# Interleaving score matmuls with the key and value projections in the context phase, splitting the row-maximum reads to match, and deepening the attention pipeline's ring and lag

A Trainium2 kernel in raw Bass, reviewed for correctness before it was run.

## The reference

~~~python
import numpy as np
import jax
import jax.numpy as jnp
def _softmax(x, axis=-1):
    return jax.nn.softmax(x, axis=axis)
def _gelu(x):
    return jax.nn.gelu(x, approximate=True)
def _silu(x):
    return jax.nn.silu(x)
def _sigmoid(x):
    return jax.nn.sigmoid(x)
def _layernorm(x, axis=-1, eps=1e-05):
    m = jnp.mean(x, axis=axis, keepdims=True)
    v = jnp.var(x, axis=axis, keepdims=True)
    return (x - m) / jnp.sqrt(v + eps)
def _scatter_add(tgt, idx, src, axis=0):
    return tgt.at[idx].add(src)
def _segment_sum(src, seg, n):
    return jax.ops.segment_sum(src, seg, n)
kernel_name = 'mk_perceiver_d1_seqx_r2_65d88d'
def setup_inputs(seed: int=0):
    np.random.seed(seed)
    _w = jnp.asarray
    def _rec_inputs():
        import jax
        import jax.numpy as jnp
        _rk = jax.random.key(seed)
        x = -0.0002928 + 1 * jax.random.normal(jax.random.fold_in(_rk, 1), (1, 512, 512), jnp.float32)
        _lenS = 512 - jax.random.randint(jax.random.fold_in(_rk, 7), (1,), 0, max(1, 512 // 4) + 1, jnp.int32)
        _lenS2 = 8192 - jax.random.randint(jax.random.fold_in(_rk, 8), (1,), 0, max(1, 8192 // 4) + 1, jnp.int32)
        _ctx_1024P = jax.random.normal(jax.random.fold_in(_rk, 11), (1, 16, 512), jnp.float32)
        _ctx_1024c = jax.random.dirichlet(jax.random.fold_in(_rk, 511), 0.3 * jnp.ones((16,), jnp.float32), (1, 8192))
        _ctx_1024t = jnp.einsum('bsk,bkd->bsd', _ctx_1024c, _ctx_1024P)
        _ctx_1024t = _ctx_1024t * jax.lax.rsqrt(jnp.mean(jnp.square(_ctx_1024t)) + 1e-12) * 0.953939
        ctx_1024 = -1.39393e-06 + 0.999914 * (_ctx_1024t + 0.3 * jax.random.normal(jax.random.fold_in(_rk, 611), (1, 8192, 512), jnp.float32))
        return (x, ctx_1024)
    x, ctx_1024 = _rec_inputs()
    def _L0_xattn_setup():
        import jax, jax.numpy as jnp
        import numpy as np
        EMB = 512
        DM = 64
        NH = 16
        key = jax.random.key(seed)
        ks = jax.random.split(key, 11)
        bs, slen = (2, 1024)
        s = 1.0 / np.sqrt(EMB)
        inp = {'Q': jax.random.normal(ks[0], (bs, slen, EMB), jnp.float32), 'K': jax.random.normal(ks[1], (bs, slen, EMB), jnp.float32), 'V': jax.random.normal(ks[2], (bs, slen, EMB), jnp.float32), 'Wq': jax.random.normal(ks[3], (EMB, DM * NH), jnp.float32) * s, 'bq': jnp.zeros((DM * NH,), jnp.float32), 'Wk': jax.random.normal(ks[4], (EMB, DM * NH), jnp.float32) * s, 'bk': jnp.zeros((DM * NH,), jnp.float32), 'Wv': jax.random.normal(ks[5], (EMB, DM * NH), jnp.float32) * s, 'bv': jnp.zeros((DM * NH,), jnp.float32), 'Wo': jax.random.normal(ks[6], (DM * NH, EMB), jnp.float32) * (1.0 / np.sqrt(DM * NH)), 'bo': jnp.zeros((EMB,), jnp.float32)}
        return inp
    _L0_xattn_all = _L0_xattn_setup()
    _L0_xattn_in = {k: v for k, v in _L0_xattn_all.items() if k in ('Wq', 'bq', 'Wk', 'bk', 'Wv', 'bv', 'Wo', 'bo')}
    del _L0_xattn_all
    def _L0_attn_setup():
        import jax, jax.numpy as jnp
        import numpy as np
        EPS = 1e-06
        D_MODEL = 512
        D_STATE = 16
        D_CONV = 4
        BATCH = 2
        SEQ = 1024
        D_INNER = 2 * D_MODEL
        DT_RANK = D_MODEL // 16
        D_FF = 4 * D_MODEL
        def rmsnorm(x, w):
            return x * w * jax.lax.rsqrt(jnp.mean(x * x, axis=-1, keepdims=True) + EPS)
        def _ssm(h, in_proj_w, conv_w, conv_b, x_proj_w, dt_proj_w, dt_proj_b, A_log, D, out_proj_w):
            d_inner, d_state = A_log.shape
            dt_rank = dt_proj_w.shape[1]
            d_conv = conv_w.shape[-1]
            bsz = h.shape[0]
            xz = jnp.einsum('bld,ed->ble', h, in_proj_w)
            xin, z = jnp.split(xz, 2, axis=-1)
            xc = jnp.swapaxes(xin, 1, 2)
            xc = jax.lax.conv_general_dilated(xc, conv_w, (1,), [(d_conv - 1, 0)], feature_group_count=d_inner)
            xin = jax.nn.silu(jnp.swapaxes(xc + conv_b[:, None], 1, 2))
            x_dbl = jnp.einsum('bld,ed->ble', xin, x_proj_w)
            dt, Bm, Cm = jnp.split(x_dbl, [dt_rank, dt_rank + d_state], axis=-1)
            delta = jax.nn.softplus(jnp.einsum('blr,dr->bld', dt, dt_proj_w) + dt_proj_b)
            A = -jnp.exp(A_log)
            def step(hstate, t):
                delta_t, B_t, C_t, x_t = t
                dA = jnp.exp(delta_t[..., None] * A)
                dBx = (delta_t * x_t)[..., None] * B_t[:, None, :]
                hstate = dA * hstate + dBx
                y = jnp.einsum('bdn,bn->bd', hstate, C_t)
                return (hstate, y)
            tm = lambda a: jnp.swapaxes(a, 0, 1)
            h0 = jnp.zeros((bsz, d_inner, d_state), h.dtype)
            _, ys = jax.lax.scan(step, h0, (tm(delta), tm(Bm), tm(Cm), tm(xin)))
            y = jnp.swapaxes(ys, 0, 1) + xin * D
            return jnp.einsum('bld,ed->ble', y * jax.nn.silu(z), out_proj_w)
        key = jax.random.key(seed)
        ks = jax.random.split(key, 12)
        s = lambda k, shape, scale=0.02: jax.random.normal(k, shape, jnp.float32) * scale
        A_log = jnp.log(jnp.broadcast_to(jnp.arange(1, D_STATE + 1, dtype=jnp.float32), (D_INNER, D_STATE)))
        return {'x': jax.random.normal(ks[0], (BATCH, SEQ, D_MODEL), jnp.float32), 'norm1_w': jnp.ones((D_MODEL,), jnp.float32), 'norm2_w': jnp.ones((D_MODEL,), jnp.float32), 'in_proj_w': s(ks[1], (2 * D_INNER, D_MODEL)), 'conv_w': s(ks[2], (D_INNER, 1, D_CONV), 0.2), 'conv_b': jnp.zeros((D_INNER,), jnp.float32), 'x_proj_w': s(ks[3], (DT_RANK + 2 * D_STATE, D_INNER)), 'dt_proj_w': s(ks[4], (D_INNER, DT_RANK), 0.1), 'dt_proj_b': jax.random.uniform(ks[5], (D_INNER,), jnp.float32, -4.0, -3.0), 'A_log': A_log, 'D': jnp.ones((D_INNER,), jnp.float32), 'out_proj_w': s(ks[6], (D_MODEL, D_INNER)), 'w1': s(ks[7], (D_FF, D_MODEL)), 'w3': s(ks[8], (D_FF, D_MODEL)), 'w2': s(ks[9], (D_MODEL, D_FF))}
    _L0_attn_all = _L0_attn_setup()
    _L0_attn_in = {k: v for k, v in _L0_attn_all.items() if k in ('norm1_w', 'norm2_w', 'in_proj_w', 'conv_w', 'conv_b', 'x_proj_w', 'dt_proj_w', 'dt_proj_b', 'A_log', 'D', 'out_proj_w', 'w1', 'w3', 'w2')}
    del _L0_attn_all
    def _L0_ffn_setup():
        import jax, jax.numpy as jnp
        import numpy as np
        D_MODEL = 512
        N_EXPERTS = 16
        TOP_K = 2
        EXPERT_DIM = 512
        SHARED_DIM = 1024
        B, T = (2, 512)
        key = jax.random.key(seed)
        ks = jax.random.split(key, 7)
        std = 0.02
        return {'x': jax.random.normal(ks[0], (B, T, D_MODEL), dtype=jnp.float32), 'router_w': jax.random.normal(ks[1], (N_EXPERTS, D_MODEL), dtype=jnp.float32) * std, 'gate_up_w': jax.random.normal(ks[2], (N_EXPERTS, D_MODEL, 2 * EXPERT_DIM), dtype=jnp.float32) * std, 'down_w': jax.random.normal(ks[3], (N_EXPERTS, EXPERT_DIM, D_MODEL), dtype=jnp.float32) * std, 'shared_gate_w': jax.random.normal(ks[4], (SHARED_DIM, D_MODEL), dtype=jnp.float32) * std, 'shared_up_w': jax.random.normal(ks[5], (SHARED_DIM, D_MODEL), dtype=jnp.float32) * std, 'shared_down_w': jax.random.normal(ks[6], (D_MODEL, SHARED_DIM), dtype=jnp.float32) * std}
    _L0_ffn_all = _L0_ffn_setup()
    _L0_ffn_in = {k: v for k, v in _L0_ffn_all.items() if k in ('router_w', 'gate_up_w', 'down_w', 'shared_gate_w', 'shared_up_w', 'shared_down_w')}
    del _L0_ffn_all
    return {'x': x, 'ctx_1024': ctx_1024, 'L0_xattn_Wq': _L0_xattn_in['Wq'], 'L0_xattn_bq': _L0_xattn_in['bq'], 'L0_xattn_Wk': _L0_xattn_in['Wk'], 'L0_xattn_bk': _L0_xattn_in['bk'], 'L0_xattn_Wv': _L0_xattn_in['Wv'], 'L0_xattn_bv': _L0_xattn_in['bv'], 'L0_xattn_Wo': _L0_xattn_in['Wo'], 'L0_xattn_bo': _L0_xattn_in['bo'], 'L0_attn_norm1_w': _L0_attn_in['norm1_w'], 'L0_attn_norm2_w': _L0_attn_in['norm2_w'], 'L0_attn_in_proj_w': _L0_attn_in['in_proj_w'], 'L0_attn_conv_w': _L0_attn_in['conv_w'], 'L0_attn_conv_b': _L0_attn_in['conv_b'], 'L0_attn_x_proj_w': _L0_attn_in['x_proj_w'], 'L0_attn_dt_proj_w': _L0_attn_in['dt_proj_w'], 'L0_attn_dt_proj_b': _L0_attn_in['dt_proj_b'], 'L0_attn_A_log': _L0_attn_in['A_log'], 'L0_attn_D': _L0_attn_in['D'], 'L0_attn_out_proj_w': _L0_attn_in['out_proj_w'], 'L0_attn_w1': _L0_attn_in['w1'], 'L0_attn_w3': _L0_attn_in['w3'], 'L0_attn_w2': _L0_attn_in['w2'], 'L0_ffn_router_w': _L0_ffn_in['router_w'], 'L0_ffn_gate_up_w': _L0_ffn_in['gate_up_w'], 'L0_ffn_down_w': _L0_ffn_in['down_w'], 'L0_ffn_shared_gate_w': _L0_ffn_in['shared_gate_w'], 'L0_ffn_shared_up_w': _L0_ffn_in['shared_up_w'], 'L0_ffn_shared_down_w': _L0_ffn_in['shared_down_w']}
def reference(x, ctx_1024, L0_xattn_Wq, L0_xattn_bq, L0_xattn_Wk, L0_xattn_bk, L0_xattn_Wv, L0_xattn_bv, L0_xattn_Wo, L0_xattn_bo, L0_attn_norm1_w, L0_attn_norm2_w, L0_attn_in_proj_w, L0_attn_conv_w, L0_attn_conv_b, L0_attn_x_proj_w, L0_attn_dt_proj_w, L0_attn_dt_proj_b, L0_attn_A_log, L0_attn_D, L0_attn_out_proj_w, L0_attn_w1, L0_attn_w3, L0_attn_w2, L0_ffn_router_w, L0_ffn_gate_up_w, L0_ffn_down_w, L0_ffn_shared_gate_w, L0_ffn_shared_up_w, L0_ffn_shared_down_w):
    import jax
    import jax.numpy as jnp
    def _L0_xattn_ref(Q, K, V, Wq, bq, Wk, bk, Wv, bv, Wo, bo):
        import jax, jax.numpy as jnp
        import numpy as np
        EMB = 512
        DM = 64
        NH = 16
        bs, q_len, _ = Q.shape
        kv_len = K.shape[1]
        scale = 1.0 / np.sqrt(DM)
        q = (scale * (Q @ Wq + bq)).reshape(bs, q_len, NH, DM)
        k = (K @ Wk + bk).reshape(bs, kv_len, NH, DM)
        v = (V @ Wv + bv).reshape(bs, kv_len, NH, DM)
        qk = jnp.einsum('nlhd,nshd->nhls', q, k)
        a = jax.nn.softmax(qk, axis=-1)
        o = jnp.einsum('nhls,nshd->nlhd', a, v).reshape(bs, q_len, NH * DM)
        return o @ Wo + bo
    def _L0_attn_ref(x, norm1_w, norm2_w, in_proj_w, conv_w, conv_b, x_proj_w, dt_proj_w, dt_proj_b, A_log, D, out_proj_w, w1, w3, w2):
        import jax, jax.numpy as jnp
        import numpy as np
        EPS = 1e-06
        D_MODEL = 512
        D_STATE = 16
        D_CONV = 4
        BATCH = 2
        SEQ = 1024
        D_INNER = 2 * D_MODEL
        DT_RANK = D_MODEL // 16
        D_FF = 4 * D_MODEL
        def rmsnorm(x, w):
            return x * w * jax.lax.rsqrt(jnp.mean(x * x, axis=-1, keepdims=True) + EPS)
        def _ssm(h, in_proj_w, conv_w, conv_b, x_proj_w, dt_proj_w, dt_proj_b, A_log, D, out_proj_w):
            d_inner, d_state = A_log.shape
            dt_rank = dt_proj_w.shape[1]
            d_conv = conv_w.shape[-1]
            bsz = h.shape[0]
            xz = jnp.einsum('bld,ed->ble', h, in_proj_w)
            xin, z = jnp.split(xz, 2, axis=-1)
            xc = jnp.swapaxes(xin, 1, 2)
            xc = jax.lax.conv_general_dilated(xc, conv_w, (1,), [(d_conv - 1, 0)], feature_group_count=d_inner)
            xin = jax.nn.silu(jnp.swapaxes(xc + conv_b[:, None], 1, 2))
            x_dbl = jnp.einsum('bld,ed->ble', xin, x_proj_w)
            dt, Bm, Cm = jnp.split(x_dbl, [dt_rank, dt_rank + d_state], axis=-1)
            delta = jax.nn.softplus(jnp.einsum('blr,dr->bld', dt, dt_proj_w) + dt_proj_b)
            A = -jnp.exp(A_log)
            def step(hstate, t):
                delta_t, B_t, C_t, x_t = t
                dA = jnp.exp(delta_t[..., None] * A)
                dBx = (delta_t * x_t)[..., None] * B_t[:, None, :]
                hstate = dA * hstate + dBx
                y = jnp.einsum('bdn,bn->bd', hstate, C_t)
                return (hstate, y)
            tm = lambda a: jnp.swapaxes(a, 0, 1)
            h0 = jnp.zeros((bsz, d_inner, d_state), h.dtype)
            _, ys = jax.lax.scan(step, h0, (tm(delta), tm(Bm), tm(Cm), tm(xin)))
            y = jnp.swapaxes(ys, 0, 1) + xin * D
            return jnp.einsum('bld,ed->ble', y * jax.nn.silu(z), out_proj_w)
        x = x + _ssm(rmsnorm(x, norm1_w), in_proj_w, conv_w, conv_b, x_proj_w, dt_proj_w, dt_proj_b, A_log, D, out_proj_w)
        h = rmsnorm(x, norm2_w)
        mlp = jnp.einsum('blf,df->bld', jax.nn.silu(jnp.einsum('bld,fd->blf', h, w1)) * jnp.einsum('bld,fd->blf', h, w3), w2)
        return x + mlp
    def _L0_ffn_ref(x, router_w, gate_up_w, down_w, shared_gate_w, shared_up_w, shared_down_w):
        import jax, jax.numpy as jnp
        import numpy as np
        D_MODEL = 512
        N_EXPERTS = 16
        TOP_K = 2
        EXPERT_DIM = 512
        SHARED_DIM = 1024
        B, T = (2, 512)
        Bb, Tt, C = x.shape
        N = Bb * Tt
        E = gate_up_w.shape[0]
        logits = jnp.einsum('btc,ec->bte', x, router_w)
        top_vals, top_idx = jax.lax.top_k(logits, TOP_K)
        gates = jax.nn.sigmoid(top_vals)
        xf = x.reshape(N, C)
        sel = top_idx.reshape(N, TOP_K)
        gw = gates.reshape(N, TOP_K)
        w_full = jnp.zeros((N, E), dtype=x.dtype).at[jnp.arange(N)[:, None], sel].add(gw)
        gu = jnp.einsum('nc,ech->neh', xf, gate_up_w)
        gate, up = jnp.split(gu, 2, axis=-1)
        h = jax.nn.silu(gate) * up
        out_all = jnp.einsum('neh,ehc->nec', h, down_w)
        moe = jnp.einsum('ne,nec->nc', w_full, out_all).reshape(Bb, Tt, C)
        sg = jnp.einsum('btc,sc->bts', x, shared_gate_w)
        su = jnp.einsum('btc,sc->bts', x, shared_up_w)
        shared = jnp.einsum('bts,cs->btc', jax.nn.silu(sg) * su, shared_down_w)
        return moe + shared
    x = x + _L0_xattn_ref(_layernorm(x, axis=-1), ctx_1024, ctx_1024, L0_xattn_Wq, L0_xattn_bq, L0_xattn_Wk, L0_xattn_bk, L0_xattn_Wv, L0_xattn_bv, L0_xattn_Wo, L0_xattn_bo)
    x = x + _L0_attn_ref(_layernorm(x, axis=-1), L0_attn_norm1_w, L0_attn_norm2_w, L0_attn_in_proj_w, L0_attn_conv_w, L0_attn_conv_b, L0_attn_x_proj_w, L0_attn_dt_proj_w, L0_attn_dt_proj_b, L0_attn_A_log, L0_attn_D, L0_attn_out_proj_w, L0_attn_w1, L0_attn_w3, L0_attn_w2)
    x = x + _L0_ffn_ref(_layernorm(x, axis=-1), L0_ffn_router_w, L0_ffn_gate_up_w, L0_ffn_down_w, L0_ffn_shared_gate_w, L0_ffn_shared_up_w, L0_ffn_shared_down_w)
    return x
_drawn_inputs = setup_inputs
def setup_inputs(seed=0):
    import zlib
    import numpy as np
    out = dict(_drawn_inputs(seed))
    spreads = {'L0_xattn_bq': (0.0, 0.1),
     'L0_xattn_bk': (0.0, 0.1),
     'L0_xattn_bv': (0.0, 0.1),
     'L0_xattn_bo': (0.0, 0.1),
     'L0_attn_norm1_w': (1.0, 0.2),
     'L0_attn_norm2_w': (1.0, 0.2),
     'L0_attn_conv_b': (0.0, 0.1),
     'L0_attn_D': (1.0, 0.2)}
    factors = {}
    for name, (base, spread) in spreads.items():
        noise = np.random.default_rng([zlib.crc32(name.encode()), seed]).standard_normal(out[name].shape)
        drawn = base * np.exp(spread * noise) if base else spread * noise
        out[name] = jnp.asarray(drawn.astype(out[name].dtype))
    for name, factor in factors.items():
        out[name] = (out[name] * factor).astype(out[name].dtype)
    return out
~~~

## The kernel before

This version passed the check below.

Parts that the change does not touch are left out, as marked.

~~~python
import math
import numpy as np
import concourse.bass as bass
from concourse import mybir
from contextlib import ExitStack
F32 = mybir.dt.float32
F16 = mybir.dt.float16
ALU = mybir.AluOpType
ACT = mybir.ActivationFunctionType
AX = mybir.AxisListType
P = 128
T = 512
D = 512
TT = T // P
DC = D // P
SA = 16.0
SW = 256.0
class Chain:
    def __init__(self, eng, sem):
        self.eng, self.sem, self.n = eng, sem, 0
    def inc(self, ins):
        self.n += 1
        return ins.then_inc(self.sem, 1)
    def wait(self):
        self.eng.wait_ge(self.sem, self.n)
# ... lines 26 to 28 left out
class Space:
# ... lines 30 to 36 left out
    def sb(self, name, shape, dt=F32):
        return self.ctx.enter_context(self.nc.sbuf_tensor(f"{self.prefix}_{name}", shape, dt))
    def ps(self, name, shape, dt=F32):
        return self.ctx.enter_context(self.nc.psum_tensor(f"{self.prefix}_{name}", shape, dt))
    def sem(self, name):
        self.sems.append(self.nc.alloc_semaphore(f"{self.prefix}_{name}"))
        return self.sems[-1]
def identity(nc, pool, tile, made):
    nc.gpsimd.memset(tile[:, :], 0.0).then_inc(made, 1)
# ... lines 46 to 48 left out
NH = 16
DH = 64
S = 8192
CK = 512
NCK = S // CK
PAIRS = NH // 2
KT = S // P
WC = 2048
WT = 2 * (NCK - 2)
def latent_queries(nc, keep, x, wq, bq, wk, wv, q_dram):
    with ExitStack() as ctx:
        m = Space(nc, ctx, "lq")
        N = NH * DH
# ... lines 62 to 81 left out
        halves = [(w, slice(h * N // 2, (h + 1) * N // 2)) for w in range(3) for h in range(2)]
        his = (wh, keep.wkh, keep.wvh)
        los = (wl, keep.wkl, keep.wvl)
        @block.sync
        def _(sp):
            sp.dma_start(xs[:, :, :], x.rearrange("(t p) d -> p t d", p=P)).then_inc(x_in, 16)
            for n, (w, cols) in enumerate(halves):
                if n >= 3:
                    sp.wait_ge(wl_ready, n - 2)
                src = (wq, wk, wv)[w].rearrange("(c p) n -> p c n", p=P)
                sp.dma_start(wf[n % 3][:, :, :], src[:, :, cols]).then_inc(w_in[n % 3], 16)
                if n == 1:
                    sp.dma_start(bqc[:, :], bq).then_inc(b_in, 16)
# ... lines 95 to 107 left out
        def _(act):
            def split(n):
                w, cols = halves[n]
                act.wait_ge(w_in[n % 3], 16 * (n // 3 + 1))
                nc.scalar.activation(his[w][:, :, cols], wf[n % 3][:, :, :], ACT.Copy, scale=SW).then_inc(wh_ready, 1)
            split(0)
            act.wait_ge(var_ready, 1)
# ... lines 115 to 121 left out
            for j in range(PAIRS):
# ... lines 123 to 131 left out
                nc.scalar.activation(qh[:, j, :], qf[:, j % 4, :], ACT.Copy).then_inc(qh_ready, 1)
                if j % 2 and j < 6:
                    split(3 + j // 2)
        @block.vector
        def _(dve):
            own = Chain(dve, own_dve)
            def split(n):
                w, cols = halves[n]
                dve.wait_ge(wh_ready, n + 1)
                nc.vector.scalar_tensor_tensor(los[w][:, :, cols], wf[n % 3][:, :, :], SW, his[w][:, :, cols],
                                               ALU.mult, ALU.subtract).then_inc(wl_ready, 1)
            dve.wait_ge(x_in, 16)
            row_factor(nc, dve, own, xs, *rows.all, var_ready, sd_ready, 1, 1e-5, False)
            for t in range(TT):
                nc.vector.tensor_scalar(xn[:, t, :], xs[:, t, :], rows.mv[:, t, 0:1], rows.rs[:, t:t + 1],
# ... lines 147 to 156 left out
            for j in range(PAIRS):
                dve.wait_ge(qh_ready, j + 1)
                nc.vector.tensor_tensor(ql[:, j, :], qf[:, j % 4, :], qh[:, j, :],
                                        ALU.subtract).then_inc(ql_ready, 1)
                if j % 2 and j < 6:
                    split(3 + j // 2)
        @block.tensor
        def _(pe):
            pe.wait_ge(made, 2)
# ... lines 166 to 170 left out
            for j in range(PAIRS):
                if j >= 4:
                    pe.wait_ge(qf_ready, j - 3)
                cols = slice(j * P, (j + 1) * P)
                product(nc, qp[:, j % 4, :], [p for c in range(DC) for p in
                                              three(wh[:, c, cols], wl[:, c, cols], xh[:, c, :], xl[:, c, :])]
                        ).then_inc(q_ready, 1)
LOG_P_MAX = math.log(256.0)
ONE_K = 256.0
SCORE = 1.0 / (SA * SA * 8)
def context_keys_values(nc, keep, ctxT, bk, kd, vd, m_dram, wpack, wsplit):
    with ExitStack() as ctx:
        m = Space(nc, ctx, "kv")
        cf = [m.sb(f"cf{i}", [P, DC, CK]) for i in range(2)]
        ch, cl = ([m.sb(f"{n}{i}", [P, DC, CK], F16) for i in range(2)] for n in ("ch", "cl"))
        bkc, bks = m.sb("bkc", [P, PAIRS]), m.sb("bks", [P, PAIRS])
        kf = m.sb("kf", [P, 4, CK])
# ... lines 188 to 194 left out
        ident = m.sb("ident", [P, P])
        kp, vp = m.ps("kp", [P, 2, CK]), m.ps("vp", [P, 2, CK])
        s1 = m.ps("s1", [P, 4, CK])
        t_in = [m.sem(f"t_in{i}") for i in range(2)]
# ... lines 199 to 202 left out
        ch_ready, cl_ready = m.sem("ch_ready"), m.sem("cl_ready")
        k_ready, s1_ready = m.sem("k_ready"), m.sem("s1_ready")
        kf_ready, kl_ready, vl_ready, s1_max = m.sem("kf_ready"), m.sem("kl_ready"), m.sem("vl_ready"), m.sem("s1_max")
        tl_ready, v_ready = m.sem("tl_ready"), m.sem("v_ready")
        kh_ready, vh_ready = m.sem("kh_ready"), m.sem("vh_ready")
        k_out = [m.sem(f"k_out{i}") for i in range(2)]
# ... lines 209 to 212 left out
        VT = 2 * (CK // P)
        MG = 4
# ... lines 215 to 242 left out
        def _(act):
            act.wait_ge(c_in[0], 16)
            nc.scalar.activation(ch[0][:, :, :], cf[0][:, :, :], ACT.Copy, scale=SA).then_inc(ch_ready, 1)
            act.wait_ge(b_ready, 1)
            def chunk(g, par, i, more, weights):
                act.wait_ge(k_out[par], 64 * (i + 1))
                act.wait_ge(v_out[par], 16 * (i + 1))
                for n in range(8):
                    act.wait_ge(k_ready, PAIRS * g + n + 1)
                    act.wait_ge(kl_ready, PAIRS * g + n + 1)
                    nc.scalar.activation(kf[:, n % 4, :], kp[:, n % 2, :], ACT.Identity,
                                         bias=bks[:, n:n + 1], scale=1.0 / SW).then_inc(kf_ready, 1)
                    act.wait_ge(kf_ready, PAIRS * g + n + 1 + 2)
                    nc.scalar.activation(ksh[par][:, n, :], kf[:, n % 4, :], ACT.Copy).then_inc(kh_ready, 1)
                    act.wait_ge(v_ready, VT * g + n + 2)
                    kt, half = n // 2, n % 2
                    nc.scalar.activation(
                        vs[par][:, half * 8:(half + 1) * 8, kt, 0:DH],
                        vp[:, n % 2, :].rearrange("p (h d) -> p h d", d=DH), ACT.Copy,
                        scale=1.0 / SW).then_inc(vh_ready, 1)
                    if more and n == 1:
                        nxt = 1 - par
                        act.wait_ge(c_in[nxt], 16 * (i + 1) + 16 * par)
                        nc.scalar.activation(ch[nxt][:, :, :], cf[nxt][:, :, :], ACT.Copy,
                                             scale=SA).then_inc(ch_ready, 1)
                    if weights and n % 4 == 3:
                        e = n // 4
                        act.wait_ge(t_in[e], 16 * (g + 1))
                        act.wait_ge(t_out[e], 32 * (g + 1))
                        nc.scalar.activation(th[e][:, :], tf[e][:, :], ACT.Copy, scale=SW).then_inc(th_ready, 1)
                act.wait_ge(kl_ready, PAIRS * (g + 1) + 4)
                for s, ks in enumerate((ksh, ksl)):
                    for hd in range(2):
                        act.dma_start(kd[s].rearrange("d (j e) n -> d j e n", e=2)[:, :, hd, bass.ds(g * CK, CK)],
                                      ks[par][hd * DH:(hd + 1) * DH, :, :]).then_inc(k_out[par], 16)
                act.wait_ge(vl_ready, VT * (g + 1) + 2)
                act.dma_start(vd.rearrange("h p s -> p h s")[:, :, bass.ds(g * CK, CK)],
                              vs[par].rearrange("p h t c -> p h (t c)")).then_inc(v_out[par], 16)
                if weights:
                    act.wait_ge(tl_ready, 2 * g + 4)
                    for e in range(2):
                        for s, t in enumerate((th, tl)):
                            act.dma_start(wsplit[s].rearrange("p w n -> p (w n)")[:, bass.ds(g * (2 * WC) + e * WC, WC)],
                                          t[e][:, :]).then_inc(t_out[e], 16)
            with act.Fori(0, NCK // 2 - 1) as i:
                for par in range(2):
                    chunk(i * 2 + par, par, i, True, True)
            for par in range(2):
                chunk(NCK - 2 + par, par, NCK // 2 - 1, par == 0, False)
            act.wait_ge(mt_ready, 1)
            nc.scalar.activation(mrow[:, :], kp[0:NH * TT, 0, 0:P], ACT.Copy).then_inc(mrow_ready, 1)
        @block.vector
        def _(dve):
            dve.sem_inc(kf_ready, 2)
            dve.sem_inc(kl_ready, 4)
            dve.sem_inc(vl_ready, 2)
            dve.sem_inc(s1_max, 2)
            dve.sem_inc(tl_ready, 2)
            dve.sem_inc(v_ready, 1)
            for par in range(2):
                dve.sem_inc(k_out[par], 64)
                dve.sem_inc(v_out[par], 16)
                dve.sem_inc(t_out[par], 32)
            dve.wait_ge(b_in, 16)
            nc.vector.tensor_scalar(bks[:, :], bkc[:, :], SA, None, ALU.mult).then_inc(b_ready, 1)
            dve.wait_ge(ch_ready, 1)
            nc.vector.scalar_tensor_tensor(cl[0][:, :, :], cf[0][:, :, :], SA, ch[0][:, :, :],
                                           ALU.mult, ALU.subtract).then_inc(cl_ready, 1)
            def maxima(g, n):
                for q in range(MG):
                    dve.wait_ge(s1_ready, g * (PAIRS * MG) + n * MG + q + 1)
                    at = (2 * n + q // 2) * TT + (q % 2) * 2
                    nc.vector.reduce_max(mx[:, bass.ds(g * (NH * TT) + at, 2)], s1[:, (q % 2) * 2:(q % 2) * 2 + 2, :],
                                         AX.X).then_inc(s1_max, 1)
            def chunk(g, par, i, more, weights):
                for n in range(8):
                    dve.wait_ge(kh_ready, PAIRS * g + n + 1)
                    nc.vector.tensor_tensor(ksl[par][:, n, :], kf[:, n % 4, :], ksh[par][:, n, :],
                                            ALU.subtract).then_inc(kl_ready, 1)
                    if n:
                        maxima(g, n - 1)
                    dve.wait_ge(vh_ready, VT * g + n + 1)
                    kt, half = n // 2, n % 2
                    hs = slice(half * 8, (half + 1) * 8)
                    nc.vector.scalar_tensor_tensor(
                        vs[par][:, hs, kt, DH:2 * DH], vp[:, n % 2, :].rearrange("p (h d) -> p h d", d=DH),
                        1.0 / SW, vs[par][:, hs, kt, 0:DH], ALU.mult, ALU.subtract).then_inc(vl_ready, 1)
                    if more and n == 1:
                        dve.wait_ge(ch_ready, g + 2)
                        nxt = 1 - par
                        nc.vector.scalar_tensor_tensor(cl[nxt][:, :, :], cf[nxt][:, :, :], SA,
                                                       ch[nxt][:, :, :], ALU.mult,
                                                       ALU.subtract).then_inc(cl_ready, 1)
                    if weights and n % 4 == 3:
                        e = n // 4
                        dve.wait_ge(th_ready, 2 * g + e + 1)
                        nc.vector.scalar_tensor_tensor(tl[e][:, :], tf[e][:, :], SW, th[e][:, :], ALU.mult,
                                                       ALU.subtract).then_inc(tl_ready, 1)
                maxima(g, 7)
            with dve.Fori(0, NCK // 2 - 1) as i:
                for par in range(2):
                    chunk(i * 2 + par, par, i, True, True)
            for par in range(2):
                chunk(NCK - 2 + par, par, NCK // 2 - 1, par == 0, False)
            dve.wait_ge(s1_max, NCK * PAIRS * MG + 2)
            nc.vector.reduce_max(mr[:, :], mx.rearrange("p (c n) -> p n c", c=NCK), AX.X).then_inc(mr_ready, 1)
            dve.wait_ge(mr_ready, 1)
            nc.vector.tensor_scalar(negm[:, :], mr[:, :], -1.0 / ONE_K, LOG_P_MAX / SCORE / ONE_K, ALU.mult,
                                    ALU.add).then_inc(negm_ready, 1)
        @block.tensor
        def _(pe):
            def scores(g, n, par):
                pe.wait_ge(kh_ready, PAIRS * g + n + 1)
                for q in range(MG):
                    pe.wait_ge(s1_max, g * (PAIRS * MG) + n * MG + q + 1)
                    for e in range(2):
                        t = (q % 2) * 2 + e
                        last = nc.tensor.matmul(s1[:, t, :], keep.qz[q // 2][:, n, t * P:(t + 1) * P],
                                                ksh[par][:, n, :], start=True, stop=True)
                    last.then_inc(s1_ready, 1)
            def chunk(g, par):
                pe.wait_ge(ch_ready, g + 1)
                pe.wait_ge(cl_ready, g + 1)
                for n in range(8):
                    pe.wait_ge(kf_ready, PAIRS * g + n + 1)
                    cols = slice(n * P, (n + 1) * P)
                    product(nc, kp[:, n % 2, :], [p for c in range(DC) for p in
                                                  three(keep.wkh[:, c, cols], keep.wkl[:, c, cols],
                                                        ch[par][:, c, :], cl[par][:, c, :])]).then_inc(k_ready, 1)
                    if n:
                        scores(g, n - 1, par)
                    pe.wait_ge(vl_ready, VT * g + n + 1)
                    kt, half = n // 2, n % 2
                    tok, cols = slice(kt * P, (kt + 1) * P), slice(half * 512, (half + 1) * 512)
                    product(nc, vp[:, n % 2, :], [p for c in range(DC) for p in
                                                  three(ch[par][:, c, tok], cl[par][:, c, tok],
                                                        keep.wvh[:, c, cols], keep.wvl[:, c, cols])]).then_inc(v_ready, 1)
                scores(g, 7, par)
            with pe.Fori(0, NCK // 2) as i:
                for par in range(2):
                    chunk(i * 2 + par, par)
            pe.wait_ge(made, 2)
            pe.wait_ge(negm_ready, 1)
            nc.tensor.transpose(kp[0:NH * TT, 0, 0:P], negm[:, :], ident[:, :]).then_inc(mt_ready, 1)
RING = 4
LAG = 2
HP = KT // 2
PARTS = (slice(0, P), slice(DH, P), slice(0, P))
NQ = 4
def attention(nc, q_dram, m_dram, kd, vd, o_parts):
    with ExitStack() as ctx:
        m = Space(nc, ctx, "at")
        qh = m.sb("qh", [P, NH * T], F16)
        ql = m.sb("ql", [P, NH * T], F16)
        k_cur = m.sb("k_cur", [P, S], F16)
        k_one = m.sb("k_one", [P, S], F16)
        vs = m.sb("vs", [P, KT, P], F16)
        ones = m.sb("ones", [P, 32], F16)
        pf = m.sb("pf", [P, RING, 2, T])
        ph, pl = (m.sb(n, [P, RING, 2, T], F16) for n in ("ph", "pl"))
        parts = m.sb("parts", [P, 3, T])
        st = m.ps("st", [P, 2, 2, T])
        acc = m.ps("acc", [P, 3, T])
        q_in, const_ready = m.sem("q_in"), m.sem("const_ready")
        k_in = [m.sem(f"k_in{i}") for i in range(NQ)]
        v_in = [m.sem(f"v_in{i}") for i in range(NQ)]
        st_ready, pf_ready, ph_ready, ph_own = (m.sem(n) for n in ("st_ready", "pf_ready", "ph_ready", "ph_own"))
        pl_ready, pv_done, acc_read, o_out = (m.sem(n) for n in ("pl_ready", "pv_done", "acc_read", "o_out"))
        block = ctx.enter_context(nc.Block())
        QP = HP // NQ
        QK = S // NQ
        DVE_HI = 3
        @block.sync
        def _(sp):
            src = q_dram.rearrange("s (h d) t -> s d h t", d=DH)
            for q, s, at in ((qh, 0, 0), (ql, 1, 0), (qh, 0, DH)):
                sp.dma_start(q[at:at + DH, :].rearrange("d (h t) -> d h t", t=T), src[s]).then_inc(q_in, 16)
            sp.wait_ge(const_ready, 4)
            sp.dma_start(ql[DH:DH + 1, :], m_dram.rearrange("(o n) -> o n", o=1)).then_inc(q_in, 16)
            def load_keys(n, q):
                cols = slice(q * QK, (q + 1) * QK)
                for k, s, at in ((k_cur, 0, 0), (k_cur, 1, DH), (k_one, 0, 0)):
                    sp.dma_start(k[at:at + DH, cols],
                                 kd[s].rearrange("d h n -> d (h n)")[:, bass.ds(n * S + q * QK, QK)]).then_inc(k_in[q], 16)
            def load_values(n, q):
                sp.dma_start(vs[:, q * 2 * QP:(q + 1) * 2 * QP, :].rearrange("p k c -> p (k c)"),
                             vd.rearrange("h p s -> p h s")[:, bass.ds(n, 1), q * QK:(q + 1) * QK]
                             .rearrange("p h s -> p (h s)")).then_inc(v_in[q], 16)
# ... lines 431 to 433 left out
            with sp.Fori(0, NH - 1) as h:
                for q in range(NQ):
                    sp.wait_ge(st_ready, h * HP + QP * (q + 1))
                    load_keys(h + 1, q)
                    sp.wait_ge(pv_done, h * HP + QP * (q + 1) + RING)
                    load_values(h + 1, q)
            sp.wait_ge(o_out, 48 * NH + 48)
# ... lines 441 to 447 left out
        def turns(eng, pair, end):
            for s in range(LAG):
                pair(0, s)
            with eng.Fori(0, NH - 1) as h:
                for s in range(LAG, HP + LAG):
                    pair(h, s)
                end(h)
            for s in range(LAG, HP):
                pair(NH - 1, s)
        @block.scalar
        def _(act):
            def hi(h, s):
                g = h * HP + s
                act.wait_ge(pf_ready, g + 1)
                act.wait_ge(pv_done, g + 1)
                nc.scalar.activation(ph[:, s % RING, :, :], pf[:, s % RING, :, :], ACT.Copy).then_inc(ph_ready, 1)
            def pair(h, s):
                g = h * HP + s
                act.wait_ge(st_ready, g + 1)
                act.wait_ge(pl_ready, g + 1)
                nc.scalar.activation(pf[:, s % RING, :, :], st[:, s % 2, :, :], ACT.Exp,
                                     scale=SCORE).then_inc(pf_ready, 1)
                if s and (s - 1) % 4 != DVE_HI:
                    hi(h, s - 1)
            def end(h):
                act.wait_ge(pv_done, h * HP + HP + RING)
                act.wait_ge(o_out, h * 48 + 48)
                for n, rows in enumerate(PARTS):
# ... lines 476 to 483 left out
        def _(dve):
            dve.sem_inc(pl_ready, RING)
            dve.sem_inc(pv_done, RING)
            dve.sem_inc(acc_read, 3)
            dve.sem_inc(o_out, 48)
            def pair(h, s):
                g = h * HP + s
                if s % 4 == DVE_HI:
                    dve.wait_ge(pf_ready, g + 1)
                    dve.wait_ge(pv_done, g + 1)
                    nc.vector.tensor_copy(ph[:, s % RING, :, :], pf[:, s % RING, :, :]).then_inc(ph_own, 1)
                    dve.wait_ge(ph_own, h * (HP // 4) + s // 4 + 1)
                else:
                    dve.wait_ge(ph_ready, h * (HP // 4 * 3) + s // 4 * 3 + s % 4 + 1)
                nc.vector.tensor_tensor(pl[:, s % RING, :, :], pf[:, s % RING, :, :], ph[:, s % RING, :, :],
                                        ALU.subtract).then_inc(pl_ready, 1)
            turns(dve, pair, lambda h: None)
        @block.tensor
        def _(pe):
            def values(h, s):
                if s % QP == 0:
                    pe.wait_ge(v_in[s // QP], 16 * (h + 1))
                if s == 0:
                    pe.wait_ge(acc_read, h * 3 + 3)
                pe.wait_ge(pl_ready, h * HP + s + 1 + RING)
                first, final = s == 0, s == HP - 1
                r = s % RING
                nc.tensor.matmul(acc[:, 0, :], vs[:, 2 * s, :], ph[:, r, 0, :], start=first, stop=False)
                nc.tensor.matmul(acc[0:DH, 0, :], vs[:, 2 * s, 0:DH], pl[:, r, 0, :], start=False, stop=False)
                nc.tensor.matmul(acc[DH:P, 1, :], vs[:, 2 * s + 1, 0:DH], pl[:, r, 1, :], start=first, stop=final)
                for e, (p, half) in enumerate((p, half) for p in (ph, pl) for half in range(2)):
                    nc.tensor.matmul(acc[e * 32:(e + 1) * 32, 2, :], ones[:, :], p[:, r, half, :],
                                     start=first, stop=final, tile_position=(0, e * 32))
                nc.tensor.matmul(acc[:, 0, :], vs[:, 2 * s + 1, :], ph[:, r, 1, :], start=False,
                                 stop=final).then_inc(pv_done, 1)
            def pair(h, s):
# ... lines 520 to 526 left out
                for e in range(2):
                    tile = slice((2 * w + e) * P, (2 * w + e + 1) * P)
                    nc.tensor.matmul(st[:, s % 2, e, :], k_cur[:, tile], qh[:, q], start=True, stop=False)
                    last = nc.tensor.matmul(st[:, s % 2, e, :], k_one[:, tile], ql[:, q], start=False, stop=True)
                last.then_inc(st_ready, 1)
                if s >= LAG:
                    values(h, s - LAG)
            pe.wait_ge(q_in, 64)
            pe.wait_ge(const_ready, 4)
            turns(pe, pair, lambda h: None)
            for s in range(HP - LAG, HP):
                values(NH - 1, s)
class W:
    O = (0, 2)
    IN = (2, 4)
    W1 = (6, 4)
    W3 = (10, 4)
    W2 = (14, 4)
    OUT = (18, 2)
    SMALL = (20, 1)
def load_split(eng, wsplit, where, hi, lo, sem):
    at, n = where
    for s, t in enumerate((hi, lo)):
        eng.dma_start(t, wsplit[s][:, at:at + n, :].rearrange("p w n -> p (w n)")).then_inc(sem, 16)
UNSCALE = 1.0 / (SA * SW)
def row_factor(nc, dve, own, src, st, mv, var, sd, rs, tmp, var_ready, sd_ready, n, eps, rms):
    for t in range(TT):
        own.inc(nc.vector.bn_stats(st[:, t, :], src[:, t, :]))
    own.wait()
    for t in range(TT):
        own.inc(nc.vector.bn_aggr(mv[:, t, :], st[:, t, :]))
    own.wait()
    if rms:
        own.done(nc.vector.tensor_tensor(tmp[:, :], mv[:, :, 0], mv[:, :, 0], ALU.mult))
        own.done(nc.vector.tensor_tensor(tmp[:, :], tmp[:, :], mv[:, :, 1], ALU.add))
        nc.vector.tensor_scalar(var[:, :], tmp[:, :], eps, None, ALU.add).then_inc(var_ready, 1)
    else:
        nc.vector.tensor_scalar(var[:, :], mv[:, :, 1], eps, None, ALU.add).then_inc(var_ready, 1)
    dve.wait_ge(var_ready, n)
    dve.wait_ge(sd_ready, n)
    own.done(nc.vector.reciprocal(rs[:, :], sd[:, :]))
    own.done(nc.vector.tensor_tensor(tmp[:, :], rs[:, :], rs[:, :], ALU.mult))
    own.done(nc.vector.tensor_tensor(tmp[:, :], tmp[:, :], var[:, :], ALU.mult))
    own.done(nc.vector.tensor_scalar(tmp[:, :], tmp[:, :], -0.5, 1.5, ALU.mult, ALU.add))
    own.done(nc.vector.tensor_tensor(rs[:, :], rs[:, :], tmp[:, :], ALU.mult))
class Rows:
    def __init__(self, m):
        self.st, self.mv = m.sb("st", [P, TT, 6]), m.sb("mv", [P, TT, 2])
        self.var, self.sd, self.rs, self.tmp = (m.sb(n, [P, TT]) for n in ("var", "sd", "rs", "tmp"))
        self.all = (self.st, self.mv, self.var, self.sd, self.rs, self.tmp)
def transpose_rows(nc, src, dst, ident, ready):
    for c in range(DC):
        for t in range(TT):
            last = nc.tensor.transpose(dst[:, c, t * P:(t + 1) * P], src[:, t, c * P:(c + 1) * P], ident[:, :])
        last.then_inc(ready, 1)
def product(nc, out, pairs):
    for n, (a, b) in enumerate(pairs):
        last = nc.tensor.matmul(out, a, b, start=(n == 0), stop=(n == len(pairs) - 1))
    return last
def three(ah, al, bh, bl):
    return [(ah, bh), (ah, bl), (al, bh)]
def project_attention(nc, keep, x, o_parts, r_dram, bv, bo, n1w, wsplit):
    with ExitStack() as ctx:
        m = Space(nc, ctx, "pa")
        a0, a1, a2 = (m.sb(f"a{i}", [P, PAIRS, T]) for i in range(3))
        rb = m.sb("rb", [P, PAIRS, T])
        dn = m.sb("dn", [P, 4, DH])
        oh, ol = (m.sb(n, [P, PAIRS, T], F16) for n in ("oh", "ol"))
        woh, wol = (m.sb(n, [P, PAIRS, D], F16) for n in ("woh", "wol"))
        bvc, bvs, nw, nws = (m.sb(n, [P, k]) for n, k in (("bvc", PAIRS), ("bvs", PAIRS), ("nw", DC), ("nws", DC)))
        bob, xs, h = m.sb("bob", [P, D]), m.sb("xs", [P, TT, D]), m.sb("h", [P, TT, D])
        rows = Rows(m)
        ident = m.sb("ident", [P, P])
        yp = m.ps("yp", [P, TT, D])
        hT = m.ps("hT", [P, DC, T])
        parts_in, den_in, small_in, w_in = m.sem("parts_in"), m.sem("den_in"), m.sem("small_in"), m.sem("w_in")
        r_ready, r_out, rb_in, own_dve = m.sem("r_ready"), m.sem("r_out"), m.sem("rb_in"), m.sem("own_dve")
        s_ready, oh_ready, ol_ready, y_ready = m.sem("s_ready"), m.sem("oh_ready"), m.sem("ol_ready"), m.sem("y_ready")
        var_ready, sd_ready, h_ready = m.sem("var_ready"), m.sem("sd_ready"), m.sem("h_ready")
        hT_ready, hh_ready, hl_ready, made = m.sem("hT_ready"), m.sem("hh_ready"), m.sem("hl_ready"), m.sem("made")
        block = ctx.enter_context(nc.Block())
        @block.sync
        def _(sp):
            for e in range(4):
                sp.dma_start(dn[:, e, :], o_parts[2][e * 32].rearrange("(p c) -> p c", p=P)).then_inc(den_in, 16)
            for hd in range(2):
                for n, (dst, rows_) in enumerate(((a0, 0), (a1, DH), (a2, DH))):
                    src = o_parts[n // 2][rows_:rows_ + DH, :].rearrange("p (j e t) -> p j e t", e=2, t=T)
                    sp.dma_start(dst[hd * DH:(hd + 1) * DH, :, :], src[:, :, hd, :]).then_inc(parts_in, 16)
            sp.dma_start(xs[:, :, :], x.rearrange("(t p) d -> p t d", p=P)).then_inc(small_in, 16)
            sp.dma_start(bob[:, :], bo.partition_broadcast(P)).then_inc(small_in, 16)
            sp.dma_start(bvc[:, :], bv).then_inc(small_in, 16)
            sp.dma_start(nw[:, :], n1w).then_inc(small_in, 16)
            load_split(sp, wsplit, W.O, woh.rearrange("p j d -> p (j d)"), wol.rearrange("p j d -> p (j d)"), w_in)
            sp.wait_ge(r_ready, 1)
            sp.dma_start(r_dram.rearrange("(p c) -> p c", p=P), dn[:, 0, :]).then_inc(r_out, 16)
            sp.wait_ge(r_out, 16)
            for hd in range(2):
                src = r_dram.rearrange("(j e t) -> j e t", e=2, t=T)[:, hd, :].partition_broadcast(DH)
                sp.dma_start(rb[hd * DH:(hd + 1) * DH, :, :], src).then_inc(rb_in, 16)
# ... lines 627 to 643 left out
        def _(dve):
# ... lines 645 to 668 left out
            own.wait()
            row_factor(nc, dve, own, keep.x1, *rows.all, var_ready, sd_ready, 1, 1e-5, False)
            for t in range(TT):
                own.inc(nc.vector.tensor_scalar(keep.a[:, t, :], keep.x1[:, t, :], rows.mv[:, t, 0:1],
                                                rows.rs[:, t:t + 1], ALU.subtract, ALU.mult))
            own.wait()
            row_factor(nc, dve, own, keep.a, *rows.all, var_ready, sd_ready, 2, 1e-6, True)
            for t in range(TT):
                nc.vector.tensor_scalar(h[:, t, :], keep.a[:, t, :], rows.rs[:, t:t + 1], None,
                                        ALU.mult).then_inc(h_ready, 1)
            for c in range(DC):
                dve.wait_ge(hh_ready, c + 1)
                nc.vector.scalar_tensor_tensor(keep.hl[:, c, :], hT[:, c, :], nws[:, c:c + 1], keep.hh[:, c, :],
                                               ALU.mult, ALU.subtract).then_inc(hl_ready, 1)
        @block.tensor
        def _(pe):
            pe.wait_ge(made, 2)
            pe.wait_ge(w_in, 32)
            pe.wait_ge(ol_ready, PAIRS)
            for t in range(TT):
                tok = slice(t * P, (t + 1) * P)
                product(nc, yp[:, t, :], [p for j in range(PAIRS)
                                          for p in three(oh[:, j, tok], ol[:, j, tok], woh[:, j, :], wol[:, j, :])]
                        ).then_inc(y_ready, 1)
            pe.wait_ge(h_ready, TT)
            transpose_rows(nc, h, hT, ident, hT_ready)
DI = 1024
DIC = DI // P
DS = 16
DR = 32
def mamba_inputs(nc, keep, convw, convb, dtb, xd_dram, wsplit):
    with ExitStack() as ctx:
# ... lines 701 to 764 left out
        def _(dve):
# ... lines 766 to 786 left out
            own.inc(nc.vector.tensor_tensor(keep.delta[:, :, :], pre[:, :, :], soft[:, :, :], ALU.add))
        @block.tensor
        def _(pe):
            pe.wait_ge(w_in, 32)
            for f in range(2 * DIC):
                if f >= 4:
                    pe.wait_ge(p_read, f - 3)
                cols = slice(f * P, (f + 1) * P)
                product(nc, zp[:, f % 4, :], [p for c in range(DC) for p in
                                              three(wh[:, c, cols], wl[:, c, cols], keep.hh[:, c, :], keep.hl[:, c, :])]
                        ).then_inc(p_ready, 1)
            pe.wait_ge(small_in, 80)
            pe.wait_ge(xil_ready, DIC)
            product(nc, xdp[:, :], [p for c in range(DIC) for p in
                                    three(xpw[0][:, c, :], xpw[1][:, c, :], xih[:, c, :], xil[:, c, :])]
                    ).then_inc(xd_ready, 1)
            pe.wait_ge(dl_ready, 1)
            for f in range(DIC):
                if f >= 2:
                    pe.wait_ge(pre_ready, f - 1)
                cols = slice(f * P, (f + 1) * P)
                product(nc, dp[:, f % 2, :], three(dtw[0][:, cols], dtw[1][:, cols], dh[:, :], dl[:, :])
                        ).then_inc(d_ready, 1)
def mamba_scan(nc, keep, a_log, dskip, xd_dram):
    HN = 4
    PASSES = DS // HN
    with ExitStack() as ctx:
# ... lines 814 to 839 left out
        def _(act):
# ... lines 841 to 847 left out
            for i, (f, q) in enumerate(passes):
                if i >= 2:
                    act.wait_ge(scanned, i - 1)
                for n in range(HN):
                    s = q * HN + n
                    last = nc.scalar.activation(da[i % 2][:, n, 1:], keep.delta[:, f, 1:], ACT.Exp,
                                                scale=aneg[:, f, s:s + 1])
                last.then_inc(da_ready, 1)
                if q == 2 and f:
                    high(f - 1)
# ... lines 858 to 896 left out
        def _(pe):
            pe.wait_ge(made, 2)
            for i, (f, q) in enumerate(passes):
# ... lines 900 to 902 left out
                for n in range(HN):
                    last = nc.tensor.matmul(yp[:, f % 2, :], ident[:, :], hs[i % 2][:, n, :],
                                            start=(q == 0 and n == 0), stop=(q == PASSES - 1 and n == HN - 1))
                last.then_inc(summed, 1)
def mamba_output(nc, keep, n2w, wsplit):
    with ExitStack() as ctx:
# ... lines 909 to 965 left out
DF = 2048
DFC = DF // P
# ... lines 968 to 1051 left out
NE = 16
NX = NE + 2
EH = 512
EHC = EH // P
# ... lines 1056 to 1125 left out
def experts(nc, keep, gates, gate_up, down, out):
    with ExitStack() as ctx:
# ... lines 1128 to 1185 left out
        def _(dve):
# ... lines 1187 to 1204 left out
            def body(e, par, turn, kind):
                for j in range(EHC):
                    dve.wait_ge(u_ready, e * EHC + j + 1)
                    dve.wait_ge(sg_ready, e * EHC + j + 1 + 2)
                    dve.wait_ge(ml_ready, e * EHC) if kind != "first" else None
                    nc.vector.scalar_tensor_tensor(mf[:, j, :], up[:, j % 2, :], SA * UNSCALE, sg[:, j, :], ALU.mult,
                                                   ALU.mult).then_inc(mf_ready, 1)
# ... lines 1212 to 1252 left out
def program(nc, x, ctxT, wq, bq, wk, bk, wv, bv, bo, n1w, n2w, convw, convb, dtb, a_log, dskip, wpack, gate_up,
            down, out):
    def scratch(name, shape, dt=F32):
        return nc.dram_tensor(name, shape, dt).ap()
# ... lines 1257 to 1315 left out
def kernel(**inputs):
# ... lines 1317 to 1320 left out
    args = [nc.dram_tensor(k, v.shape, mybir.dt.from_np(v.dtype), kind="ExternalInput").ap()
            for k, v in arrays.items()]
    out = nc.dram_tensor("out", [T, D], F32, kind="ExternalOutput").ap()
# ... lines 1324 to 1327 left out
~~~

## The change

The context phase used to issue all four score groups of a head pair in one burst between the key product and the value product, so TensorE waited on VectorE's maxima. Each projection's twelve matmuls are now cut into two accumulating halves, with one score group placed after each half. VectorE reads the maxima two groups at a time, around its low-half subtraction. In attention, the softmax ring grows from 4 to 8 slots and the value matmuls trail the scores by three pairs instead of two, giving ScalarE and VectorE more slack.

~~~diff
--- before.py
+++ after.py
@@ -307,21 +307,23 @@
             nc.vector.tensor_scalar(bks[:, :], bkc[:, :], SA, None, ALU.mult).then_inc(b_ready, 1)
             dve.wait_ge(ch_ready, 1)
             nc.vector.scalar_tensor_tensor(cl[0][:, :, :], cf[0][:, :, :], SA, ch[0][:, :, :],
                                            ALU.mult, ALU.subtract).then_inc(cl_ready, 1)
-            def maxima(g, n):
-                for q in range(MG):
+            def maxima(g, n, first):
+                for q in (first, first + 1):
                     dve.wait_ge(s1_ready, g * (PAIRS * MG) + n * MG + q + 1)
                     at = (2 * n + q // 2) * TT + (q % 2) * 2
                     nc.vector.reduce_max(mx[:, bass.ds(g * (NH * TT) + at, 2)], s1[:, (q % 2) * 2:(q % 2) * 2 + 2, :],
                                          AX.X).then_inc(s1_max, 1)
             def chunk(g, par, i, more, weights):
                 for n in range(8):
+                    if n:
+                        maxima(g, n - 1, 0)
                     dve.wait_ge(kh_ready, PAIRS * g + n + 1)
                     nc.vector.tensor_tensor(ksl[par][:, n, :], kf[:, n % 4, :], ksh[par][:, n, :],
                                             ALU.subtract).then_inc(kl_ready, 1)
                     if n:
-                        maxima(g, n - 1)
+                        maxima(g, n - 1, 2)
                     dve.wait_ge(vh_ready, VT * g + n + 1)
                     kt, half = n // 2, n % 2
                     hs = slice(half * 8, (half + 1) * 8)
                     nc.vector.scalar_tensor_tensor(
@@ -337,9 +339,10 @@
                         e = n // 4
                         dve.wait_ge(th_ready, 2 * g + e + 1)
                         nc.vector.scalar_tensor_tensor(tl[e][:, :], tf[e][:, :], SW, th[e][:, :], ALU.mult,
                                                        ALU.subtract).then_inc(tl_ready, 1)
-                maxima(g, 7)
+                maxima(g, 7, 0)
+                maxima(g, 7, 2)
             with dve.Fori(0, NCK // 2 - 1) as i:
                 for par in range(2):
                     chunk(i * 2 + par, par, i, True, True)
             for par in range(2):
@@ -350,11 +353,13 @@
             nc.vector.tensor_scalar(negm[:, :], mr[:, :], -1.0 / ONE_K, LOG_P_MAX / SCORE / ONE_K, ALU.mult,
                                     ALU.add).then_inc(negm_ready, 1)
         @block.tensor
         def _(pe):
-            def scores(g, n, par):
+            def scores(g, n, par, groups):
+                if n < 0:
+                    return
                 pe.wait_ge(kh_ready, PAIRS * g + n + 1)
-                for q in range(MG):
+                for q in groups:
                     pe.wait_ge(s1_max, g * (PAIRS * MG) + n * MG + q + 1)
                     for e in range(2):
                         t = (q % 2) * 2 + e
                         last = nc.tensor.matmul(s1[:, t, :], keep.qz[q // 2][:, n, t * P:(t + 1) * P],
@@ -365,28 +370,32 @@
                 pe.wait_ge(cl_ready, g + 1)
                 for n in range(8):
                     pe.wait_ge(kf_ready, PAIRS * g + n + 1)
                     cols = slice(n * P, (n + 1) * P)
-                    product(nc, kp[:, n % 2, :], [p for c in range(DC) for p in
-                                                  three(keep.wkh[:, c, cols], keep.wkl[:, c, cols],
-                                                        ch[par][:, c, :], cl[par][:, c, :])]).then_inc(k_ready, 1)
-                    if n:
-                        scores(g, n - 1, par)
+                    pairs = [p for c in range(DC) for p in three(keep.wkh[:, c, cols], keep.wkl[:, c, cols],
+                                                                 ch[par][:, c, :], cl[par][:, c, :])]
+                    product(nc, kp[:, n % 2, :], pairs[:6], stop=False)
+                    scores(g, n - 1, par, (0,))
+                    product(nc, kp[:, n % 2, :], pairs[6:], start=False).then_inc(k_ready, 1)
+                    scores(g, n - 1, par, (1,))
                     pe.wait_ge(vl_ready, VT * g + n + 1)
                     kt, half = n // 2, n % 2
                     tok, cols = slice(kt * P, (kt + 1) * P), slice(half * 512, (half + 1) * 512)
-                    product(nc, vp[:, n % 2, :], [p for c in range(DC) for p in
-                                                  three(ch[par][:, c, tok], cl[par][:, c, tok],
-                                                        keep.wvh[:, c, cols], keep.wvl[:, c, cols])]).then_inc(v_ready, 1)
-                scores(g, 7, par)
+                    pairs = [p for c in range(DC) for p in three(ch[par][:, c, tok], cl[par][:, c, tok],
+                                                                 keep.wvh[:, c, cols], keep.wvl[:, c, cols])]
+                    product(nc, vp[:, n % 2, :], pairs[:6], stop=False)
+                    scores(g, n - 1, par, (2,))
+                    product(nc, vp[:, n % 2, :], pairs[6:], start=False).then_inc(v_ready, 1)
+                    scores(g, n - 1, par, (3,))
+                scores(g, 7, par, range(MG))
             with pe.Fori(0, NCK // 2) as i:
                 for par in range(2):
                     chunk(i * 2 + par, par)
             pe.wait_ge(made, 2)
             pe.wait_ge(negm_ready, 1)
             nc.tensor.transpose(kp[0:NH * TT, 0, 0:P], negm[:, :], ident[:, :]).then_inc(mt_ready, 1)
-RING = 4
-LAG = 2
+RING = 8
+LAG = 3
 HP = KT // 2
 PARTS = (slice(0, P), slice(DH, P), slice(0, P))
 NQ = 4
 def attention(nc, q_dram, m_dram, kd, vd, o_parts):
@@ -578,11 +587,11 @@
     for c in range(DC):
         for t in range(TT):
             last = nc.tensor.transpose(dst[:, c, t * P:(t + 1) * P], src[:, t, c * P:(c + 1) * P], ident[:, :])
         last.then_inc(ready, 1)
-def product(nc, out, pairs):
+def product(nc, out, pairs, start=True, stop=True):
     for n, (a, b) in enumerate(pairs):
-        last = nc.tensor.matmul(out, a, b, start=(n == 0), stop=(n == len(pairs) - 1))
+        last = nc.tensor.matmul(out, a, b, start=(start and n == 0), stop=(stop and n == len(pairs) - 1))
     return last
 def three(ah, al, bh, bl):
     return [(ah, bh), (ah, bl), (al, bh)]
 def project_attention(nc, keep, x, o_parts, r_dram, bv, bo, n1w, wsplit):
~~~

## The check

The check is the build for the chip, then a run in the instruction-level simulator with its race detector on. The run must end, and the outputs must be finite and agree with the reference within bounds. The ways it can end:

A. it passes
B. a data race: two accesses to the same memory (SBUF, PSUM or DRAM) that nothing orders, a PSUM bank conflict among them
C. a semaphore race: a wait that different increments can meet, or an increment or clear that is not ordered with a wait and can change what the wait sees
D. deadlock or hang: instructions wait on each other for ever, whether the build finds the cycle, the simulator stops, or the run times out
E. NaN or inf turns up in an output or on the way
F. wrong values: finite, but they differ from the reference by more than the check allows
G. a read of memory that was never written or still holds another tile's data, or an access out of bounds
H. the build refuses the kernel: no space, an operand or instruction that the hardware rules do not allow, or a check of the builder such as low-precision accumulation
I. the chip stops the program with an error

## The review, before the run

**Deadlock in the context phase (most risk).** TensorE now stops in the middle of a key product and in the middle of a value product.

- Key product n stops at score group (n-1,0). That needs `kh_ready` for n-1 and `s1_max >= 32g + 4(n-1) + 1`. With the initial 2, this means group (n-2,2) has been read.
- VectorE reads (n-2,2) in its trip n-1, after `ksl` of n-1. That needs only `kh` of n-1, which ScalarE writes before it waits for value product n-1.
- Value product n stops at (n-1,2), which needs (n-1,0) read. VectorE does that at the head of trip n, before waiting for `kh` of n. It must first finish trip n-1, which needs `vh` of n-1, and hence a value product already issued.
- The trips that also wait on `ch_ready` (n=1) or `th_ready` (n=3, 7) depend on ScalarE work that follows `vh` of the same trip. They do not depend on later TensorE work.
- At chunk end, `scores(g, 7, par, range(MG))` meets `maxima(g, 7, 0)` and `maxima(g, 7, 2)`. Groups 0 and 1 need (6,2) and (6,3), which are read in trip 7.

No cycle is found.

**Counts.** Groups still run 0 to 3 per n on both engines. That is 32 increments of `s1_ready` and of `s1_max` per chunk. The final wait, `NCK * PAIRS * MG + 2` = 514, equals 512 plus the initial 2. `k_ready` and `v_ready` are still incremented once per n, on the second half only. For n=0, `if n < 0: return` matches VectorE's `if n:`.

**PSUM in the context phase.**
- `kp`, `vp` and `s1` take 2+2+4 banks. A score's `start=True` clears only its own `s1` bank, so the open `kp` or `vp` group keeps its written bits.
- `pairs[:6], stop=False` followed by `pairs[6:], start=False` gives one start, one stop and the same summation order.
- `s1` halves alternate by `q % 2`, and `s1_max` guards reuse two groups later.
- `kp[n % 2]` is still guarded by `kf_ready` and `vp[n % 2]` by `vl_ready`, both before the first half.

**Operand reuse.** `ch[nxt]` is rewritten after `v_ready` shows the current chunk's value product 1 done, and TensorE finishes in order. `ksh[par]` is rewritten two chunks later, after a newer `k_ready`. The later score reads stay inside both.

**Attention ring.**
- Every ring offset uses the name: `dve.sem_inc(pl_ready, RING)`, `dve.sem_inc(pv_done, RING)`, `+ 1 + RING` in `values`, `+ RING` in `load_values` and in `end`.
- HP=32 is divisible by 8, so `s % RING` is consistent across heads.
- Exp into slot g waits `pl_ready >= g+1`, so pair g-8 has been consumed. `hi` and the VectorE copy wait `pv_done >= g+1`, so the value matmuls of g-8 are done.

**Attention lag.**
- The loop covers s=3..34 and `values` gets 0..31. The tail `range(HP - LAG, HP)` gives 29, 30, 31.
- `ph_ready` and `ph_own` targets use 4 as the ScalarE/VectorE split, independent of RING, and continue correctly for s≥32.
- `end(h)` needs pair 31's values. These need scores 34 and `pl` of 31, both reachable before ScalarE enters `end`. VectorE may sit on pair 34 until the next head, but nothing in `end` needs that pair.
- Keys for head h+1, quarter 0 are requested after `st_ready` h·32+8, well before s=32.

**Space.** Attention's SBUF is five 16 KiB tiles, `pf` 32 KiB, `ph` and `pl` 16 KiB each, and `parts` 6 KiB: about 150 KiB per partition. The Trainium skill's SBUF page puts the usable size near 208 KiB. Even if the 32 KiB of key/value weights and an estimated 16 KiB for `qz` stayed allocated, it would fit. PSUM is 4+3 banks, unchanged.

**Numerics and other callers.** Values are unchanged, and `product` defaults keep other callers as before.

**Least trust.** The wait protecting `st[:, s % 2]` at the top of attention's TensorE `pair` is not shown. It must use the two-buffer distance rather than LAG. Under LAG=3, a guard tied to LAG would let pair 2 overwrite `st[:, 0]` while exp 0 reads it. Other buffer guards in this file use the literal depth (`if f >= 2`, `if j >= 4`), which suggests it is sound.

A 87%, B 5%, C 1%, D 3%, E 0.5%, F 1%, G 0.5%, H 1.5%, I 0.5%

Forecast: A

## The result

The version passed the check.

## Why

The riskiest place is the new stop inside each product. TensorE stops before issuing score group (n-1,0) inside key product n, and before (n-1,2) inside value product n. With `dve.sem_inc(s1_max, 2)` and `pe.wait_ge(s1_max, g * (PAIRS * MG) + n * MG + q + 1)`, each group needs the group two places earlier to have been read. So (n-1,0) needs (n-2,2), and (n-1,2) needs (n-1,0).

VectorE reads (n-2,2) in its trip n-1, before that trip's `vh_ready` wait. It reads (n-1,0) at the head of trip n, through `maxima(g, n - 1, 0)`. Getting there takes `vh` of n-1, hence value product n-1, which TensorE issued before key product n. Neither stop therefore needs the product that it interrupts.

A small slip would close a cycle. In VectorE's trip n, put both `maxima` calls behind `dve.wait_ge(vh_ready, VT * g + n + 1)`. TensorE, inside value product n, then waits for the read of (n-1,0). VectorE holds that read behind `vh` of n, and ScalarE cannot write `vh` of n until `v_ready` of n, which only the second half raises. Not run.

The accumulation stays whole because the first half has `stop=False` and the second `start=False`. The score between them starts a group in another bank: each `s1[:, t, :]` is 512 fp32, one full bank, and so is each `kp` and `vp` slot. The PSUM page of the Trainium skill says a starting matmul clears written bits in its own bank and leaves other banks alone. On a chip, had the second half kept the default `start=True`, it would have overwritten the first six products, giving finite wrong sums. Not run.

Within `s1`, groups with even q use banks 0 and 1, odd q banks 2 and 3. `s1_max` orders each write after the read two groups back. Each chunk still makes 32 increments, so the last wait, `NCK * PAIRS * MG + 2` = 514, is met exactly.

In attention, `RING = 8` divides HP = 32. Pair 32 of head h is consumed by `values(h+1, 0)`. It is written at slot 32 % 8 = 0 and read at slot 0. A ring of 6 would write slot 2 and read slot 0. Not run.

- `pf` is rewritten after `act.wait_ge(pl_ready, g + 1)`, which with 8 initial counts means pair g-8 has been subtracted.
- `ph` is rewritten after `pv_done` reaches g+1, which means the value matmuls of g-8 are done.
- `pl` has no separate wait on `pv_done` when ScalarE makes the high half. VectorE's wait on `ph_ready` carries it, because `hi` waited on `pv_done` first. In the other trips VectorE waits itself.

With `LAG = 3` the loop runs s = 3 to 34. ScalarE leaves the high half of pair 34 for the next head's first trip, where `hi(h, s - 1)` at s = 3 names the same pair. `end(h)` needs values up to pair 31 only.

TensorE's guard on `st[:, s % 2]` and its key waits stand in lines left out. The pass shows they served in this run, not how they are written. Nothing shown tells whether the interleaving is faster, or how long any of these waits lasts.

## On a chip

The pass leaves open whether the interleaving saves time on a chip, since no timing is shown. It also leaves real engine overlap unmeasured: the Trainium skill's PSUM page says two engines in one bank and quadrant at the same time raise an error there, and in the code shown it is the semaphore counts above that keep TensorE out of the `s1` banks VectorE is reading.

## The review in hindsight

The forecast was right. The deciding step was tracing both mid-product stops back to reads that VectorE reaches without needing the product in progress: "before waiting for `kh` of n. It must first finish trip n-1, which needs `vh` of n-1, and hence a value product already issued." The bank count for the open accumulation group closed the accumulation risk, and the totals of 32 per chunk and 514 closed the counts.

One link was left out. The ring check covers `pf` and `ph`, but not the rewrite of `pl`, which is ordered after the value matmuls through `ph_ready` or VectorE's own `pv_done` wait. It holds, but a ring of three buffers calls for three answers.

Naming the `st` guard as least trusted was fair, because those lines are left out above and the lag had changed next to a two-slot buffer.

## What to carry to other kernels

When a product is split so that another engine's result is awaited in its middle, check that reaching that result never requires the product itself to finish. Check too that only the first half starts the accumulation and that whatever runs between the halves starts its group in a different PSUM bank or in different quadrants of the bank. When a ring is deepened, check that its length divides the trips per outer pass if slots are chosen by the inner index, that the initial semaphore credits follow the new length, and that for every buffer in the ring some chain of waits orders each rewrite after the slot's last readers.
